# A change to a kernel

A Trainium2 kernel in raw Bass. Each change is traced through the code before it is run; then its result is given, and at the end why.

## The inputs

From the reference program:

~~~python
kernel_name = 'mk_vit_tower_cls_d4_tok_img768_r4_d547cc'
~~~

The reference program's inputs, by name, type and shape:

~~~text
x: float32 [8, 3, 128, 128]
cls_tok: float32 [1, 1, 192]
L0_tok_w_patch: float32 [768, 192]
L0_tok_b_patch: float32 [192]
L0_tok_g1: float32 [192]
L0_tok_beta1: float32 [192]
L0_tok_w_qkv: float32 [192, 2304]
L0_tok_w_out: float32 [768, 192]
L0_tok_b_out: float32 [192]
L0_tok_g2: float32 [192]
L0_tok_beta2: float32 [192]
L0_tok_w_ff1: float32 [192, 768]
L0_tok_b_ff1: float32 [768]
L0_tok_w_ff2: float32 [768, 192]
L0_tok_b_ff2: float32 [192]
L0_attn_Wq: float32 [192, 768]
L0_attn_Wk: float32 [192, 768]
L0_attn_Wv: float32 [192, 384]
L0_attn_Wg: float32 [192, 384]
L0_attn_Wo: float32 [384, 192]
L0_attn_gn_weight: float32 [384]
L0_attn_gn_bias: float32 [384]
L0_ffn_router_w: float32 [16, 192]
L0_ffn_w1: float32 [192, 3072]
L0_ffn_w2: float32 [3072, 192]
L1_attn_W_Q: float32 [12, 192, 64]
L1_attn_b_Q: float32 [12, 64]
L1_attn_W_K: float32 [12, 192, 64]
L1_attn_b_K: float32 [12, 64]
L1_attn_W_V: float32 [12, 192, 64]
L1_attn_b_V: float32 [12, 64]
L1_attn_W_O: float32 [12, 64, 192]
L1_attn_b_O: float32 [192]
L1_ffn_router_w: float32 [192, 8]
L1_ffn_w1: float32 [8, 192, 768]
L1_ffn_w2: float32 [8, 768, 192]
L2_attn_w_qkv: float32 [576, 192]
L2_attn_b_qkv: float32 [576]
L2_attn_w_proj: float32 [192, 192]
L2_attn_b_proj: float32 [192]
L2_ffn_fc1_w: float32 [768, 192]
L2_ffn_fc1_b: float32 [768]
L2_ffn_fc2_w: float32 [192, 768]
L2_ffn_fc2_b: float32 [192]
L2_ffn_gate_pair: float32 [6, 2, 192]
L2_ffn_atom_in_w: float32 [5, 768, 192]
L2_ffn_atom_in_b: float32 [5, 768]
L2_ffn_atom_out_w: float32 [5, 192, 768]
L2_ffn_atom_out_b: float32 [5, 192]
L2_ffn_balance_bias: float32 [6, 2]
L3_attn_w_q: float32 [8, 192, 96]
L3_attn_w_k: float32 [8, 192, 96]
L3_attn_w_v: float32 [8, 192, 96]
L3_attn_w_o: float32 [8, 96, 192]
L3_attn_rel_emb: float32 [8, 199, 96, 1]
L3_ffn_slots: float32 [64, 192]
L3_ffn_scale: float32 [64]
L3_ffn_fc1_weight: float32 [64, 192, 768]
L3_ffn_fc1_bias: float32 [64, 768]
L3_ffn_fc2_weight: float32 [64, 768, 192]
L3_ffn_fc2_bias: float32 [64, 192]
L3_ffn_norm_weight: float32 [192]
~~~

## The kernel

This version passes the check below. Parts that the changes do not touch are left out, as marked.

~~~python
from contextlib import ExitStack
import numpy as np
import concourse.bass as bass
from concourse import mybir
F32 = mybir.dt.float32
BF16 = mybir.dt.bfloat16
F32R = mybir.dt.float32r
I32 = mybir.dt.int32
ALU = mybir.AluOpType
ACT = mybir.ActivationFunctionType
AX = mybir.AxisListType
B = 8
PATCHES = 64
T = PATCHES + 1
N = B * T
HALF = N // 2
D = 192
KC, KP = 2, 96
MLP = 768
HC = MLP // 128
SLOTS = 64
EPS = 1e-5
WARM = 8
E0, E1, ATOMS, NCLS = 16, 8, 5, 6
WIDTHS0 = [128] * 8 + [256] * 8
NC_TOK = NCLS * B
# ... lines 27 to 35 left out
RESIDENT = dict(
    ones=128, ident=128, group_ones=128,
# ... lines 38 to 53 left out
    at, out = 0, {}
# ... lines 55 to 61 left out
        self.sem, self.base, self.total = sem, 0, 0
    def take(self, total):
        part = Signal(self.sem)
        part.base, part.total = self.base, total
        self.base += total
        return part
    def at(self, n):
        assert 1 <= n <= self.total, (n, self.total)
        return self.sem, self.base + n
class Order:
    def __init__(self, sem):
        self.sem, self.n = sem, 0
# ... lines 74 to 101 left out
def norm_stage(e, gamma=None, beta=None, split=True):
# ... lines 103 to 112 left out
    hi, lo = (t[:, :, :].rearrange("p k (u n) -> p k u n", u=2) for t in (e.xn_hi, e.xn_lo))
# ... lines 114 to 130 left out
    def vector(dve):
        def low_half(u):
            dve.wait_ge(*high.at(u + 1))
            dve.tensor_tensor(lo[:, :, u, :], xn[:, :, u, :], hi[:, :, u, :], ALU.subtract).then_inc(low.sem, 1)
# ... lines 135 to 155 left out
    def scalar(act):
# ... lines 157 to 164 left out
        for u in range(parts):
            act.wait_ge(*xn_ready.at(u + 1))
            act.activation(hi[:, :, u, :], xn[:, :, u, :], ACT.Copy).then_inc(high.sem, 1)
    e.add(tensor=tensor, vector=vector, scalar=scalar)
def project_stage(e, units, ready, first=None):
# ... lines 170 to 173 left out
    def tensor(pe):
        def product(i, u):
            rows, parts, _, _ = units[i]
# ... lines 177 to 194 left out
    def scalar(act):
        for i in range(0, n, 2):
            rows, _, dst, bias = units[i]
# ... lines 198 to 200 left out
    def vector(dve):
        for i in range(1, n, 2):
            rows, _, dst, bias = units[i]
            dve.wait_ge(*ps_ready.at(i + 1))
            src = e.ps[0:rows, 2 * (i % 4):2 * (i % 4) + 2, 0:HALF]
            if bias is None:
                dve.tensor_copy(halves(dst), src).then_inc(by_dve.sem, 1)
            else:
                dve.tensor_scalar(halves(dst), src, bias, None, ALU.add).then_inc(by_dve.sem, 1)
    e.add(tensor=tensor, scalar=scalar, vector=vector)
def split_weights(e, weights, ready):
    n = len(weights)
    high_ready, low_ready = e.sig["ffn_up_hi"].take(n), e.sig["ffn_up_lo"].take(n)
    before = e.h_ready
    def part(half, i):
        rows = weights[i].shape[2]
# ... lines 217 to 220 left out
    def high(act, i):
        act.activation(part(e.down_high, i), weights[i], ACT.Copy).then_inc(high_ready.sem, 1)
# ... lines 223 to 238 left out
    def products(pe, i, u, dst):
        wh, wl = part(e.down_high, i), part(e.down_low, i)
        for k in range(KC):
            xh, xl = e.xn_hi[:, k, u * HALF:(u + 1) * HALF], e.xn_lo[:, k, u * HALF:(u + 1) * HALF]
            for m, (w, x) in enumerate(((wh, xh), (wh, xl), (wl, xh))):
                last = pe.matmul(dst, w[:, k, :], x, start=(k == 0 and m == 0), stop=(k == KC - 1 and m == 2))
# ... lines 245 to 247 left out
    e.add(scalar=first_scalar)
    return v
def project_split_stage(e, v, units):
# ... lines 251 to 270 left out
    def scalar(act):
        for i in range(n):
            act.wait_ge(*ps_ready.at(i + 1))
            if i % 2 == 0:
                act.activation(halves(units[i][1]), banks(i), ACT.Copy).then_inc(by_act.sem, 1)
# ... lines 276 to 281 left out
    e.add(tensor=tensor, scalar=scalar, gpsimd=v.gpsimd, vector=vector)
def rotate_stage(e, v, units, perm, ready):
    n = len(units)
    split_ready = e.split_ready
    sig = lambda name: e.sig["rot_" + name].take(n)
    x_ps, x_sb, x_hi, x_lo = sig("ps"), sig("x"), e.sig["ffn_hid_hi"].take(n), e.sig["ffn_hid_lo"].take(n)
    swapped, cosed, sined, turned = sig("swapped"), sig("cosed"), sig("sined"), sig("turned")
    perm_ready = e.sig["rot_perm"].take(1)
    e.rotated = turned.at(n)
# ... lines 291 to 322 left out
    def scalar(act):
        for i in range(n):
# ... lines 325 to 332 left out
            act.activation(xh[:, i % 2, :], x[:, i % 2, :], ACT.Copy).then_inc(x_hi.sem, 1)
# ... lines 334 to 337 left out
    def cos_gpsimd(pool, i):
        pool.wait_ge(*x_sb.at(i + 1))
        if i >= 2:
            pool.wait_ge(*turned.at(i - 1))
# ... lines 342 to 345 left out
    def vector(dve):
# ... lines 347 to 352 left out
        for i in range(n):
# ... lines 354 to 356 left out
            if i >= 1:
                dve.wait_ge(*turned.at(i))
# ... lines 359 to 364 left out
            dve.tensor_tensor(units[i][3], xcos[:, i % 2, :], xsin[:, :], ALU.add).then_inc(turned.sem, 1)
    v.after_low = cos_gpsimd
    e.add(tensor=tensor, scalar=scalar, gpsimd=gpsimd, vector=vector)
def attention_stage(e, kind, wv, ready, q_of, k_of, heads, dv, scale, t0=0, b_v=None, causal=None, bias=None,
# ... lines 369 to 379 left out
    z_ready, p_ready = e.sig["att_z"].take(soft), e.sig["att_p"].take(soft)
# ... lines 381 to 383 left out
    if kind == "softmax":
        s_read = z_ready
# ... lines 386 to 399 left out
    def tensor(pe):
# ... lines 401 to 421 left out
        def turn(b):
# ... lines 423 to 425 left out
            for i in range(hh):
                for par in range(2):
                    last = pe.transpose(e.ps[0:tn, 4 + par, i * tn:(i + 1) * tn],
                                        z[0:tn, b % 2, par, i * tn:(i + 1) * tn], e.ident[0:tn, 0:tn])
            last.then_inc(pt_ps.sem, 1)
        def outputs(b):
# ... lines 432 to 435 left out
            for i in range(hh):
                for par in range(2):
                    h = 2 * i + par
                    rows = slice(64 * par, 64 * par + 64) if paired else slice(0, dv)
                    last = pe.matmul(e.ps[rows, 6 + par, i * tn:(i + 1) * tn], vb[0:tn, b % 2, h * dv:(h + 1) * dv],
# ... lines 441 to 451 left out
    def scalar(act):
        def values(b):
# ... lines 454 to 456 left out
            src = e.ps[0:tn, 2:2 + vg, 0:384]
            dst = vb[0:tn, b % 2, 0:vw].rearrange("p (g n) -> p g n", g=vg)
            act.activation(dst, src, ACT.Copy).then_inc(v_sb.sem, 1)
        def turned(b):
# ... lines 461 to 463 left out
            act.activation(pt[0:tn, b % 2, :, 0:hh * tn], e.ps[0:tn, 4:6, 0:hh * tn], ACT.Copy)\
               .then_inc(pt_sb.sem, 1)
        for i in range(B + lag):
            if i >= lag and not retention:
                turned(i - lag)
            if i < B:
                values(i)
                if not retention:
                    act.wait_ge(*z_ready.at(i + 1))
# ... lines 473 to 482 left out
    def vector(dve):
        def before(b):
            dve.wait_ge(*s_ps.at(b + 1))
            src = e.ps[0:tn, 0:2, 0:hh * tn]
            if retention:
                if b >= 2:
                    dve.wait_ge(*o_ps.at(b - 1))
                dve.tensor_tensor(pt[0:tn, b % 2, :, 0:hh * tn], src, mask, ALU.mult).then_inc(s_read.sem, 1)
# ... lines 491 to 493 left out
            if kind == "softmax":
                src4 = src.rearrange("p u (h n) -> p u h n", n=tn)
                e.dve_order.settle(dve, dve.tensor_reduce(e.mx[0:tn, :, 0:hh], src4, AX.X, ALU.max))
                dve.tensor_tensor(zv(b), src4, bc(e.mx[0:tn, :, 0:hh], b), ALU.subtract).then_inc(z_ready.sem, 1)
                return
            if kind == "causal":
                for par in range(2):
                    last = dve.scalar_tensor_tensor(
                        out=zv(b)[:, par], in0=src[:, par].rearrange("p (h n) -> p h n", n=tn),
# ... lines 503 to 509 left out
            else:
                for par in range(2):
                    last = dve.scalar_tensor_tensor(out=z[0:tn, b % 2, par, 0:hh * tn], in0=src[:, par],
# ... lines 513 to 516 left out
            dve.tensor_tensor(zv(b), zv(b), bc(e.mx[0:tn, :, 0:hh], b), ALU.subtract).then_inc(z_ready.sem, 1)
# ... lines 518 to 522 left out
        def outputs(b):
            dve.wait_ge(*o_ps.at(b + 1))
            for par in range(2):
                src = (e.ps[64 * par:64 * par + 64, 6 + par, 0:hh * tn] if paired
                       else e.ps[0:dv, 6 + par, 0:hh * tn]).rearrange("p (h n) -> p h n", n=tn)
                dst = (e.oT[64 * par:64 * par + 64, 0:hh, cols(b)] if paired
                       else e.oT[0:dv, par:2 * hh:2, cols(b)])
                if b_v is None:
                    last = dve.tensor_copy(dst, src)
                else:
                    own = b_v[64 * par:64 * par + 64, :].unsqueeze(2).to_broadcast([64, hh, tn])
                    last = dve.tensor_tensor(dst, src, own, ALU.add)
# ... lines 535 to 545 left out
    e.add(tensor=tensor, scalar=scalar, gpsimd=gpsimd, vector=vector)
# ... lines 547 to 557 left out
    e.add(tensor=tensor, vector=lambda dve: add_halves(e, dve, ps_ready, added, 4, bias))
    e.h_ready, e.h_half = [added.at(2)], [added.at(1)]
def ffn_stage(e, first, entries, func, bias=None, out_bias=None, expert_of=None, ready=(), add=None, beside=None):
    n = entries * HC
    sig = lambda name, count=n: e.sig["ffn_" + name].take(count)
    up_ps, acted, down, out = sig("up"), sig("act"), sig("down", n - 1), sig("out", 2)
# ... lines 564 to 567 left out
    for i in range(entries):
        e.up_used.append(up_ps.at(HC * (i + 1)))
        e.down_used.append(down.at(HC * (i + 1)) if i < entries - 1 else out.at(2))
    split_ready = e.split_ready
    def up_w(c):
        w = e.w_up[:, (first + c // HC) % RING, :].rearrange("p (k n) -> p k n", k=KC)
        return w[:, :, 128 * (c % HC):128 * (c % HC) + 128]
    def down_w(c):
        return e.w_down[:, (first + c // HC) % RING, D * (c % HC):D * (c % HC) + D]
# ... lines 577 to 582 left out
    def load(eng, loaded, c):
        if c % HC == 0:
            entry = first + c // HC
            eng.wait_ge(loaded[entry % RING], 16 * (entry // RING + 1))
    def tensor(pe):
# ... lines 588 to 595 left out
        def dn(c):
# ... lines 597 to 607 left out
            if c < n - 1:
                last.then_inc(down.sem, 1)
# ... lines 610 to 625 left out
    def scalar(act):
        def high_up(c):
# ... lines 628 to 630 left out
            act.activation(up_half(e.up_high, c), up_w(c), ACT.Copy).then_inc(up_hi.sem, 1)
        for c in range(min(3, n)):
            high_up(c)
        for c in range(n + 1):
            if c < n:
                act.wait_ge(*up_ps.at(c + 1))
                if c >= 4:
                    act.wait_ge(*down.at(c - 3))
                act.activation(halves(hid(c)), e.ps[:, 2 * (c % 2):2 * (c % 2) + 2, 0:HALF], func,
                               bias=0.0 if bias is None else bias[:, c:c + 1]).then_inc(acted.sem, 1)
            if c >= 1:
                act.wait_ge(*gated.at(c))
                act.activation(e.hid_high[:, (c - 1) % 4, :], hid(c - 1), ACT.Copy).then_inc(hid_hi.sem, 1)
# ... lines 644 to 656 left out
    def vector(dve):
        def high_down(c):
            load(dve, e.down_loaded, c)
            if c >= 4:
                dve.wait_ge(*down.at(c - 3))
# ... lines 662 to 681 left out
    e.add(tensor=tensor, scalar=scalar, gpsimd=gpsimd, vector=vector)
    e.h_ready, e.h_half = ([added.at(1)], None) if add else ([added.at(2)], [added.at(1)])
def router_stage(e, router, experts, topk):
    lg_ps, z_ready, p_ready = e.sig["rt_ps"].take(1), e.sig["att_z"].take(1), e.sig["att_p"].take(1)
    g_ready = e.sig["rt_g"].take(1)
    turned, hi_ready, lo_ready = e.sig["rt_turned"].take(1), e.sig["rt_hi"].take(1), e.sig["rt_lo"].take(1)
# ... lines 688 to 695 left out
    lg = e.ps[0:T, 0, 0:B * experts].rearrange("p (b x) -> p b x", b=B)
    def bc(ap):
        return ap.unsqueeze(2).to_broadcast([T, B, experts])
    def tensor(pe):
        pe.wait_ge(*xn_ready)
        for b in range(B):
            for k in range(KC):
                last = pe.matmul(lg[:, b, :], e.xn[:, k, b * T:(b + 1) * T],
# ... lines 704 to 706 left out
        for b in range(B):
            last = pe.matmul(e.ps[0:experts, 6 + b // 4, (b % 4) * T:(b % 4 + 1) * T], pv[:, b, :],
                             e.ident[0:T, 0:T], start=True, stop=True)
        last.then_inc(turned.sem, 1)
# ... lines 711 to 721 left out
    def scalar(act):
        act.wait_ge(*z_ready.at(1))
        act.activation(pv, pv, ACT.Exp).then_inc(p_ready.sem, 1)
        for x in range(0, experts, 2):
            act.wait_ge(*rep_ps.at(x + 1))
            act.activation(halves(e.gates[:, x, :]), e.ps[:, 2 * (x % 4):2 * (x % 4) + 2, 0:HALF], ACT.Copy)\
               .then_inc(by_act.sem, 1)
    def vector(dve):
        dve.wait_ge(*lg_ps.at(1))
        e.dve_order.settle(dve, dve.tensor_reduce(sm[:, :], lg, AX.X, ALU.max))
        dve.tensor_tensor(pv, lg, bc(sm[:, :]), ALU.subtract).then_inc(z_ready.sem, 1)
# ... lines 733 to 746 left out
        dve.wait_ge(*turned.at(1))
        src = e.ps[0:experts, 6:8, 0:HALF]
        dve.tensor_copy(halves(gt[0]), src).then_inc(hi_ready.sem, 1)
        dve.wait_ge(*hi_ready.at(1))
        dve.tensor_tensor(halves(gt[1]), src, halves(gt[0]), ALU.subtract)\
# ... lines 752 to 756 left out
    e.add(tensor=tensor, scalar=scalar, vector=vector)
def build(nc, a, scratch, out):
    e = Env()
    e.scratch = scratch
    with ExitStack() as ctx:
# ... lines 762 to 773 left out
        def field(name, rows=128):
            at, n = res_at[name]
            return res[0:rows, at:at + n]
        def packed(stage, name, rows=128):
            at, n = pack_at[stage][0][name]
            return pack_buf[("tok", "ret", "rope", "quant", "rel").index(stage) % 2][0:rows, at:at + n]
        e.field, e.packed = field, packed
        e.ones, e.ident = field("ones"), field("ident")
        w_up = sb("w_up", [128, RING, KC * MLP])
        e.w_up = w_up[0:KP, :, :]
        e.w_down = sb("w_down", [128, RING, HC * D])
# ... lines 785 to 793 left out
        big = [sb(n, [128, 8, N]) for n in ("q_or_gates", "k_or_gates")]
        e.hid_high, e.hid_low = over(("hid_high", [128, 4, N]), ("hid_low", [128, 4, N]))
        big.append(sb("o_or_patches", [128, 8, N]))
        e.qT, e.kT, e.oT = big
        e.big = big
# ... lines 799 to 801 left out
        def part_of(buf):
            def part(at, rows, shape):
# ... lines 804 to 807 left out
                return buf[0:rows, at:at + n].rearrange(f"p ({names}) -> p {names}",
# ... lines 809 to 831 left out
        e.ps = ctx.enter_context(nc.psum_tensor("ps", [128, 8, 512], F32))
# ... lines 833 to 838 left out
        e.sig = {n: Signal(sem(n)) for n in names}
# ... lines 840 to 849 left out
        def add(**k):
            for name, f in k.items():
                progs[name].append(f)
        e.add = add
        e.a = a
        e.nc = nc
        e.sem = sem
# ... lines 857 to 862 left out
        def first_vector(dve):
            e.dve_order.settle(dve, dve.memset(e.eps[:, :], EPS))
            dve.wait_ge(e.res_loaded, 16)
            dve.tensor_copy(e.one_hot[:, :], e.ident[0:E0, 0:E0])
# ... lines 867 to 870 left out
        add(scalar=first_scalar, vector=first_vector, tensor=first_tensor, gpsimd=first_gpsimd)
# ... lines 872 to 926 left out
    e.add(scalar=scalar)
def kc(ap, width):
    return lambda k, lo=0, hi=width: ap[:, k * width + lo:k * width + hi]
# ... lines 930 to 943 left out
def stage_tok_attn(e):
# ... lines 945 to 948 left out
    project_split_stage(e, v, [(128, dst[:, c, :]) for dst in (e.qT, e.kT) for c in range(6)])
# ... lines 950 to 959 left out
    def add(dve, added):
        for j in range(KC):
            last = dve.scalar_tensor_tensor(
                out=halves(e.h[:, j, :]), in0=e.ps[0:KP, 4 + 2 * j:6 + 2 * j, 0:HALF],
                scalar=e.field("tok_b_ff2")[0:KP, j:j + 1], in1=halves(e.h[:, j, :]), op0=ALU.add, op1=ALU.add)
        e.dve_order.settle(dve, last)
        hv = e.h[:, :, :].rearrange("p k (b t) -> p k b t", t=T)
        dve.tensor_copy(hv[:, :, :, 0], e.field("cls", KP).unsqueeze(2).to_broadcast([KP, KC, B]))\
           .then_inc(added.sem, 1)
    ffn_stage(e, ENTRY_TOK, 1, ACT.Gelu, e.field("tok_b_ff1"), add=add)
def stage_retention(e):
    pk = lambda n, rows=128: e.packed("ret", n, rows)
# ... lines 972 to 976 left out
    rotate_stage(e, v, [(None, pk("cos_" + n), pk("sin_" + n), dst[:, c, :])
                        for n, dst in (("q", e.qT), ("k", e.kT)) for c in range(6)], pk("perm"), [loaded])
# ... lines 979 to 1021 left out
    def scalar(act):
# ... lines 1023 to 1025 left out
        act.activation(mean[:, :], e.ps[:, 7, 0:G], ACT.Sqrt, bias=e.eps[:, :], scale=1.0 / (64 * T))\
# ... lines 1027 to 1030 left out
    e.add(tensor=tensor, scalar=scalar, vector=vector)
# ... lines 1032 to 1034 left out
def gates_view(e):
    class G:
        def __getitem__(self, key):
            p, x, t = key
            return e.big[x // 8][p, x % 8, t]
# ... lines 1040 to 1048 left out
def stage_rope_attn(e):
    pk = lambda n, rows=128: e.packed("rope", n, rows)
# ... lines 1051 to 1055 left out
    rotate_stage(e, v, [(e.field(bn)[:, c:c + 1], pk("cos"), pk("sin"), dst[:, c, :])
                        for bn, dst in (("b_q", e.qT), ("b_k", e.kT)) for c in range(6)], pk("perm"), [loaded])
# ... lines 1058 to 1063 left out
def rel_bias(e):
    summed = e.sig["rb_sum"].take(1)
# ... lines 1066 to 1077 left out
def stage_moe1(e):
# ... lines 1079 to 1090 left out
    ffn_stage(e, ENTRY_MOE1, E1, ACT.Gelu, expert_of=lambda c: c // HC, ready=e.gated, beside=beside)
    e.add(scalar=bias_write)
# ... lines 1093 to 1095 left out
def quant_weights(e):
# ... lines 1097 to 1099 left out
    at = [e.pack_at["quant"][1]]
    def ints(rows, n):
        lo = at[0]
        at[0] += n // 2
        return spare[0:rows, lo:lo + n // 2].bitcast(BF16)
# ... lines 1105 to 1113 left out
    def step(dve, n):
        if n == 0:
            dve.wait_ge(e.pack_loaded[1], 32)
            dve.tensor_copy(v.ident16, e.ident)
# ... lines 1118 to 1120 left out
        do = lambda ins: e.dve_order.settle(dve, ins)
        do(dve.tensor_reduce(scale, w, AX.X, ALU.max, apply_absolute_value=True))
        do(dve.tensor_scalar(scale, scale, 1.0 / QMAX, EPS_Q, ALU.mult, ALU.max))
        do(dve.reciprocal(inverse, scale))
        do(dve.tensor_scalar(w, w, inverse, ROUND, ALU.mult, ALU.add))
        last = dve.tensor_scalar(w_int, w, ROUND, QMAX, ALU.subtract, ALU.min)
# ... lines 1127 to 1130 left out
def stage_quant(e):
# ... lines 1132 to 1134 left out
    x_int = e.big[0][0:KP, 6, :].bitcast(BF16)
    qkv16 = e.big[1][:, 3:8, :].rearrange("p c n -> p (c n)").bitcast(BF16)[:, 0:9 * N]\
        .rearrange("p (c n) -> p c n", c=9)
    ctx16 = qkv16[:, 0:PADC, :]
    raw = lambda c: (e.big[0][:, c, :] if c < 6 else e.big[1][:, c - 6, :])
    ctx = e.big[2][:, 0:PADC, :]
# ... lines 1141 to 1169 left out
    def w_scalar(act):
        act.wait_ge(*wT_ps.at(1))
        for b in range(3):
            n = min(1024, 2 * 9 * 128 - 1024 * b)
            act.activation(wT[:, 1024 * b:1024 * b + n], ps16(4 + b)[0:KP, 0:n], ACT.Copy)
        act.wait_ge(*wT_ps.at(2))
        act.activation(wpT, ps16(7)[:, 0:PADC * D], ACT.Copy).then_inc(wT_sb.sem, 1)
    norm_stage(e, split=False)
    x_ready = e.xn_ready
    e.add(tensor=w_tensor, scalar=w_scalar)
    e.add(scalar=e.bias_read)
# ... lines 1181 to 1201 left out
    e.add(vector=x_vector, gpsimd=peak_gpsimd(1))
# ... lines 1203 to 1261 left out
    e.add(tensor=proj_tensor, scalar=proj_scalar)
    e.add(vector=r_vector, scalar=r_scalar, gpsimd=peak_gpsimd(2))
# ... lines 1264 to 1266 left out
    spare_rows = e.big[0][0:T, 0:3, :].rearrange("p c n -> p (c n)")
# ... lines 1268 to 1318 left out
    def scalar(act):
        def values(b):
# ... lines 1321 to 1323 left out
            act.activation(v16[:, 384 * (b % 2):384 * (b % 2) + 384], ps16(4)[0:T, 0:384], ACT.Copy)\
# ... lines 1325 to 1328 left out
        for b in range(B):
# ... lines 1330 to 1332 left out
            act.activation(e16, bufs(b)[2], ACT.Copy).then_inc(sg["e16"].sem, 1)
# ... lines 1334 to 1336 left out
            act.activation(eT.rearrange("p (i n) -> p i n", i=12),
                           ps16(5)[0:T, 0:792].rearrange("p (i n) -> p i n", i=12)[:, :, 0:T], ACT.Copy)\
               .then_inc(sg["eT_sb"].sem, 1)
            act.wait_ge(*sg["o_ps"].at(b + 1))
            act.activation(ctx[:, :, b * T:b * T + T], e.ps[:, 6, 0:PADC * T].rearrange("p (c n) -> p c n", c=PADC),
                           ACT.Copy).then_inc(sg["o_sb"].sem, 1)
# ... lines 1343 to 1411 left out
    e.add(tensor=tensor, scalar=scalar, gpsimd=gpsimd, vector=vector)
# ... lines 1413 to 1443 left out
    e.add(vector=c_vector, gpsimd=peak_gpsimd(3), tensor=c_tensor)
    e.h_ready, e.h_half = [added.at(1)], None
    e.pack_b_free = e.h_ready
def stage_routes(e):
    norm_stage(e)
    x_ready = e.xn_ready
    R = 2
    part = e.part_of(e.big[1][:, :, :].rearrange("p c n -> p (c n)"))
    do = lambda dve, ins: e.dve_order.settle(dve, ins)
    cl = part(1600, KP, [KC, NCLS, B])
    prod = part(1700, KP, [KC, R, NCLS, B])
    c2 = part(1900, KP, [KC, NC_TOK])
    gw = e.field("gate_pair", KP).rearrange("p (k r n) -> p k r n", k=KC, r=R)
    gw2 = part(2000, KP, [KC, R * NCLS])
    lens = part(2030, 128, [NC_TOK + R * NCLS])
    lg = part(2100, 128, [R, NCLS, B])
    m = part(2200, 128, [NCLS, B])
    gate = part(2300, 128, [R, NCLS, B])
    H = [part(2400 + 288 * r, 128, [HC, NCLS, B]) for r in range(R)]
    pre = [part(3000 + 288 * i, 128, [HC, NCLS, B]) for i in range(2)]
    res = [part(3600 + 96 * r, KP, [KC, NCLS, B]) for r in range(R)]
    hv = e.h[:, :, :].rearrange("p k (b t) -> p k t b", t=T)
    xv = e.xn[:, :, :].rearrange("p k (b t) -> p k t b", t=T)
    sq_ready, dots, lens_ready = e.sig["g_sq"].take(1), e.sig["g_dots"].take(1), e.sig["g_lens"].take(1)
    z_ready, p_ready = e.sig["att_z"].take(1), e.sig["att_p"].take(1)
    def g_tensor(pe):
# ... lines 1470 to 1481 stand in the diff
        dve.wait_ge(*x_ready)
        do(dve, dve.tensor_copy(cl, xv[:, :, 0:NCLS, :]))
        for k in range(KC):
            dve.tensor_tensor(prod[:, k], cl[:, k].unsqueeze(1).to_broadcast([KP, R, NCLS, B]),
                              gw[:, k].unsqueeze(3).to_broadcast([KP, R, NCLS, B]), ALU.mult)
# ... lines 1487 to 1499 stand in the diff
        both = lambda ap: ap.unsqueeze(1).to_broadcast([128, R, NCLS, B])
        dve.tensor_tensor(lg, lg, both(m), ALU.subtract).then_inc(z_ready.sem, 1)
        dve.wait_ge(*p_ready.at(1))
        do(dve, dve.tensor_tensor(m, lg[:, 0], lg[:, 1], ALU.add))
        do(dve, dve.reciprocal(m, m))
        do(dve, dve.tensor_tensor(lg, lg, both(m), ALU.mult))
# ... lines 1506 to 1512 stand in the diff
                hp = e.h[:, j, u * HALF:(u + 1) * HALF].rearrange("p (b t) -> p b t", t=T)[:, :, NCLS:]
                last = dve.scalar_tensor_tensor(
                    out=hp, in0=e.ps[0:KP, 4 + 2 * j + u, 0:HALF].rearrange("p (b t) -> p b t", t=T)[:, :, NCLS:],
# ... lines 1516 to 1525 stand in the diff
        for a in range(ATOMS):
            entry = ENTRY_ATOM + a
            pe.wait_ge(e.up_loaded[entry % RING], 16 * (entry // RING + 1))
            if a >= 2:
                pe.wait_ge(*pre_ready.at(a - 1))
            w = e.w_up[:, entry % RING, :].rearrange("p (k n) -> p k n", k=KC)
            for c in range(HC):
                for k in range(KC):
                    last = pe.matmul(e.ps[:, a % 2, NC_TOK * c:NC_TOK * c + NC_TOK], w[:, k, 128 * c:128 * c + 128],
                                     cl[:, k].rearrange("p n b -> p (n b)"), start=(k == 0), stop=(k == KC - 1))
            last.then_inc(up.sem, 1)
        pe.wait_ge(*acted.at(ATOMS))
        for a in range(ATOMS):
            entry = ENTRY_ATOM + a
# ... lines 1540 to 1557 stand in the diff
            dve.wait_ge(*up.at(a + 1))
            if a >= 2:
                dve.wait_ge(*acted.at(a - 1))
            dve.tensor_tensor(pre[a % 2].rearrange("p c n b -> p c (n b)"),
# ... lines 1562 to 1568 stand in the diff
                                      ob[:, r].unsqueeze(3).to_broadcast([KP, KC, NCLS, B]), ALU.add))
            do(dve, dve.tensor_tensor(res[r], res[r], gate[0:KP, r].unsqueeze(1).to_broadcast([KP, KC, NCLS, B]),
                                      ALU.mult))
        do(dve, dve.tensor_tensor(res[0], res[0], res[1], ALU.add))
        dve.tensor_tensor(hv[:, :, 0:NCLS, :], hv[:, :, 0:NCLS, :], res[0], ALU.add).then_inc(added.sem, 1)
    e.add(tensor=tensor, scalar=scalar, vector=vector)
    e.h_ready, e.h_half = [added.at(1)], None
def stage_rel_attn(e):
    bias = e.zf[0:T, :, 0:4 * T]
    flipped, bias_sb = e.sig["rb_flip"].take(1), e.sig["rb_sb"].take(1)
    h_before = e.h_ready
    def b_vector(dve):
        dve.wait_ge(*flipped.at(1))
        for u in range(2):
            for par in range(2):
                last = dve.tensor_copy(bias[:, par, 2 * u * T:2 * u * T + 2 * T].rearrange("p (h n) -> p h n", n=T),
                                       e.ps[0:T, 4 + u, 0:HALF].rearrange("p (h n) -> p h n", n=T)[:, par:4:2, :])
# ... lines 1586 to 1595 left out
    e.add(vector=b_vector, tensor=b_tensor)
# ... lines 1597 to 1600 left out
    project_split_stage(e, v, [(96, dst[0:96, h, :]) for dst in (e.qT, e.kT) for h in range(8)])
# ... lines 1602 to 1607 left out
def stage_slots(e):
    norm_stage(e, split=False)
    do = lambda dve, ins: e.dve_order.settle(dve, ins)
    S = SLOTS
    xr, tok = e.big[0][0:KP, 0:2, :], e.big[0][0:KP, 2:4, :]
    ytop, ybot = e.big[0][:, 4, 0:S * B], e.big[0][:, 5, 0:S * B // 2]
    y2 = e.big[0][0:KP, 6:8, 0:S * B].rearrange("p k (s b) -> p k s b", b=B)
    disp = e.big[1][0:S, 0, :].rearrange("p (b t) -> p b t", b=B)
    comb = e.big[1][0:T, 1, 0:S * B].rearrange("p (b s) -> p b s", b=B)
    dispT = e.big[1][0:T, 2, 0:S * B].rearrange("p (b s) -> p b s", b=B)
    combT = e.big[1][0:S, 3, :].rearrange("p (b t) -> p b t", b=B)
    xrow = e.big[1][0:T, 4:7, :].rearrange("p c n -> p (c n)")[:, 0:B * D]
    yrow = e.big[2][0:S, 0:3, :].rearrange("p c n -> p (c n)")[:, 0:B * D]
    rms = e.big[1][0:KP, 7, :]
# ... lines 1622 to 1624 left out
    names = "sl2 sln slr slt_ps slt_sb ms_sq ms_ps ms_std xr l_sq l_ps l_n tok rows lg_ps w t_ps t_sb y_ps y_sb".split()
# ... lines 1626 to 1628 left out
    def ones_sum(pe, src, bank):
        for u in range(2):
            for k in range(KC):
                last = pe.matmul(e.ps[0:KP, bank + u, 0:HALF], e.ones[0:KP, 0:KP], halves(src[:, k, :])[:, u, :],
                                 start=(k == 0), stop=(k == KC - 1))
        return last
    def tensor(pe):
        pe.wait_ge(*s["slr"].at(1))
        for k in range(KC):
            last = pe.transpose(e.ps[0:KP, 7, k * S:k * S + S], sl[:, k * KP:(k + 1) * KP], e.ident[0:S, 0:S])
# ... lines 1639 to 1655 left out
        for b in range(B):
            for k in range(KC):
                last = pe.transpose(e.ps[0:T, 4 + b // 2, (b % 2) * D + k * KP:(b % 2) * D + k * KP + KP],
                                    xr[:, k, b * T:b * T + T], e.ident[0:KP, 0:KP])
        last.then_inc(s["rows"].sem, 1)
        pe.wait_ge(*s["w"].at(1))
        for b in range(B):
            pe.transpose(e.ps[0:T, 3, b * S:b * S + S], disp[:, b, :], e.ident[0:S, 0:S])
        for b in range(B):
            last = pe.transpose(e.ps[0:S, b // 4, (b % 4) * T:(b % 4) * T + T], comb[:, b, :], e.ident[0:T, 0:T])
        last.then_inc(s["t_ps"].sem, 1)
        pe.wait_ge(*s["t_sb"].at(1))
        for lo, m in ((0, 128), (128, 64)):
            for b in range(B):
                last = pe.matmul(e.ps[0:m, 4 + lo // 128, b * S:b * S + S], xrow[:, b * D + lo:b * D + lo + m],
                                 dispT[:, b, :], start=True, stop=True)
        last.then_inc(s["y_ps"].sem, 1)
    def scalar(act):
        act.wait_ge(*s["sl2"].at(1))
        act.activation(sn[:, 1:2], sn[:, 0:1], ACT.Sqrt).then_inc(s["sln"].sem, 1)
# ... lines 1676 to 1681 left out
        act.activation(halves(e.std[:, :]), e.ps[0:KP, 2:4, 0:HALF], ACT.Sqrt).then_inc(s["l_n"].sem, 1)
        act.wait_ge(*s["ms_ps"].at(1))
        act.activation(halves(rms), e.ps[0:KP, 0:2, 0:HALF], ACT.Sqrt, bias=e.eps[0:KP, :], scale=1.0 / D)\
# ... lines 1685 to 1688 left out
    def vector(dve):
        slots = e.field("slots", S)
        do(dve, dve.tensor_tensor(sl2[:, :], slots, slots, ALU.mult))
        dve.tensor_reduce(sn[:, 0:1], sl2[:, :], AX.X, ALU.add).then_inc(s["sl2"].sem, 1)
        dve.wait_ge(*s["sln"].at(1))
        do(dve, dve.tensor_scalar(sn[:, 1:2], sn[:, 1:2], 1e-5, None, ALU.max))
        do(dve, dve.reciprocal(sn[:, 1:2], sn[:, 1:2]))
# ... lines 1696 to 1702 left out
        do(dve, dve.scalar_tensor_tensor(out=e.std[:, :], in0=rms, scalar=1e-5, in1=e.std[:, :], op0=ALU.mult,
                                         op1=ALU.max))
        do(dve, dve.reciprocal(e.std[:, :], e.std[:, :]))
        for dst, scale, ready in ((tok, e.std[:, :], "tok"), (xr, rms, "xr")):
            if ready == "xr":
                do(dve, dve.reciprocal(rms, rms))
            for k in range(KC):
                last = dve.scalar_tensor_tensor(out=dst[:, k, :], in0=e.xn[:, k, :],
# ... lines 1711 to 1717 left out
        do(dve, dve.tensor_reduce(md.rearrange("p (u b) -> p u b", u=2), lgd, AX.X, ALU.max))
        do(dve, dve.tensor_reduce(mc, lgc, AX.X, ALU.max))
# ... lines 1720 to 1723 left out
        dve.wait_ge(*s["rows"].at(1))
        dve.tensor_copy(xrow.rearrange("p (q n) -> p q n", q=4), e.ps[0:T, 4:8, 0:2 * D])
        dve.wait_ge(*s["p"].at(1))
        do(dve, dve.tensor_reduce(sd, disp, AX.X, ALU.add))
        do(dve, dve.tensor_reduce(sc, comb, AX.X, ALU.add))
        do(dve, dve.reciprocal(sd, sd))
        do(dve, dve.reciprocal(sc, sc))
# ... lines 1731 to 1741 left out
    e.add(tensor=tensor, scalar=scalar, vector=vector)
# ... lines 1743 to 1745 left out
    sig = {n: e.sig["sl_" + n] for n in "stat up h turn1 pre act down y turn2 out".split()}
    place = e.slot_places
    b1 = e.field("slot_b1").rearrange("p (c s) -> p c s", c=HC)
    b2 = e.field("slot_b2", KP).rearrange("p (k s) -> p k s", k=KC)
    stat = e.part(600, 128, [2, 6, GR])
    gel = e.part(1000, 128, [2, GS, HC, GR])
    preb = e.part(2600, 128, [2, HC * GR])
# ... lines 1753 to 1763 left out
    def slot_gpsimd(pool):
# ... lines 1765 to 1770 left out
        def body(i, final):
            for v in range(2):
# ... lines 1773 to 1777 left out
                for half in range(2):
                    rows = slice(64 * half, 64 * half + 64)
                    pool.wait_ge(sig["stat"].sem, 3 * g + half + 1)
                    pool.tensor_copy(strided(f[rows], GS * GR + half * B, [48, 2], [1, B]),
                                     ybot[rows, bass.ds(g * 2 * B, 2 * B)].rearrange("p (u b) -> p u b", b=B))\
# ... lines 1783 to 1785 left out
    def slot_tensor(pe):
# ... lines 1787 to 1798 left out
        def turn1(i, v):
# ... lines 1800 to 1802 left out
            for c in range(HC):
                last = pe.matmul(e.ps[:, 4, GR * c:GR * c + GR], hrow[:, v, 128 * c:128 * c + 128],
                                 e.ident[0:GR, 0:GR], start=True, stop=True)
            last.then_inc(sig["turn1"].sem, 1)
        def dn(i, v):
# ... lines 1808 to 1810 left out
            for p in range(2):
                pe.wait_ge(e.slot_loaded[4 * v + 2 + p], 16 * (i + 1))
                w = place[4 * v + 2 + p].rearrange("p (u c n) -> p u c n", u=2, c=HC)
                for u in range(2):
                    for c in range(HC):
                        last = pe.matmul(e.ps[0:GR, 5 + v, 0:D], gel[:, v, 2 * p + u, c, :], w[:, u, c, :],
                                         start=(p == 0 and u == 0 and c == 0), stop=(p == 1 and u == 1 and c == HC - 1))
                last.then_inc(sig["down"].sem, 1)
        def turn2(i, v):
# ... lines 1820 to 1822 left out
            for k in range(KC):
                last = pe.matmul(e.ps[0:KP, 7, GR * k:GR * k + GR], yo[:, v, KP * k:KP * k + KP],
                                 e.ident[0:GR, 0:GR], start=True, stop=True)
# ... lines 1826 to 1844 left out
    def slot_scalar(act):
        def body(i, final):
            for v in range(2):
# ... lines 1848 to 1850 left out
                act.activation(hrow[:, v].rearrange("p (n m) -> p n m", n=2), e.ps[0:GR, 2 * v:2 * v + 2, 0:384],
                               ACT.Copy).then_inc(sig["h"].sem, 1)
                act.wait_ge(sig["pre"].sem, g + 1)
                since(act, sig["down"], 2 * g - 2)
                out = strided(gel[:, v].rearrange("p u c r -> p (u c r)"), 0, [GR, HC], [HC * GR + B, GS], [1, B])
                act.activation(out, preb[:, v].rearrange("p (c u b) -> p c u b", c=HC, u=GS), ACT.Gelu)\
# ... lines 1857 to 1859 left out
    def slot_vector(dve):
        def out(i, v):
# ... lines 1862 to 1864 left out
            dve.tensor_tensor(e.big[0][0:KP, 6:8, bass.ds(g * GR, GR)].rearrange("p k (u b) -> p k u b", b=B),
                              e.ps[0:KP, 7, 0:KC * GR].rearrange("p (k u b) -> p k u b", k=KC, b=B), bias, ALU.add)\
               .then_inc(sig["out"].sem, 1)
        def body(i, final):
            for v in range(2):
# ... lines 1870 to 1872 left out
                bias = b1[:, :, bass.ds(g * GS, GS)].unsqueeze(3).to_broadcast([128, HC, GS, B])
                dve.tensor_tensor(preb[:, v].rearrange("p (c u b) -> p c u b", c=HC, u=GS),
                                  e.ps[:, 4, 0:HC * GR].rearrange("p (c u b) -> p c u b", c=HC, u=GS), bias, ALU.add)\
# ... lines 1876 to 1880 left out
                dve.wait_ge(sig["down"].sem, 2 * g + 2)
# ... lines 1882 to 1885 left out
    def slot_sync(sp):
# ... lines 1887 to 1898 left out
        with sp.Fori(0, GROUPS // 2 - 1) as i:
            for v in range(2):
                for p in range(4):
                    n = 4 * v + p
                    sp.wait_ge(sig["up" if p < 2 else "down"].sem, 2 * (2 * i + v) + p % 2 + 1)
                    sp.dma_start(place[n], e.a["slot_w"][8 * (i + 1) + n]).then_inc(e.slot_loaded[n], 16)
    e.add(gpsimd=slot_gpsimd, tensor=slot_tensor, scalar=slot_scalar, vector=slot_vector, sync=slot_sync)
    turned, rows_sb = e.sig["so_yr_ps"].take(1), e.sig["so_yr_sb"].take(1)
    out_ps, added = e.sig["out_ps"].take(1), e.sig["h_ready"].take(1)
    def o_tensor(pe):
        pe.wait_ge(e.sig["sl_out"].sem, GROUPS)
        for b in range(B):
            for k in range(KC):
                last = pe.transpose(e.ps[0:S, b // 2, (b % 2) * D + k * KP:(b % 2) * D + k * KP + KP],
                                    y2[:, k, :, b], e.ident[0:KP, 0:KP])
        last.then_inc(turned.sem, 1)
        pe.wait_ge(*rows_sb.at(1))
        for j in range(KC):
            for b in range(B):
                last = pe.matmul(e.ps[0:KP, 4 + 2 * j + b // 4, (b % 4) * T:(b % 4) * T + T],
                                 yrow[:, b * D + j * KP:b * D + j * KP + KP], combT[:, b, :], start=True, stop=True)
        last.then_inc(out_ps.sem, 1)
    def o_vector(dve):
        dve.wait_ge(*turned.at(1))
        dve.tensor_copy(yrow.rearrange("p (q n) -> p q n", q=4), e.ps[0:S, 0:4, 0:2 * D]).then_inc(rows_sb.sem, 1)
        dve.wait_ge(*out_ps.at(1))
        for j in range(KC):
            last = dve.tensor_tensor(halves(e.h[:, j, :]), e.ps[0:KP, 4 + 2 * j:6 + 2 * j, 0:HALF],
                                     halves(e.h[:, j, :]), ALU.add)
        last.then_inc(added.sem, 1)
    e.add(tensor=o_tensor, vector=o_vector)
    e.h_ready, e.h_half = [added.at(1)], None
# ... lines 1931 to 1937 stand in the diff
ALL_STAGES = [stage_embed, stage_tok_attn, stage_tok_ffn, stage_retention, stage_moe0, stage_rope_attn, stage_moe1,
              stage_quant, stage_routes, stage_rel_attn, stage_slots]
def pack_fields(fields, values):
    at, n = offsets(fields)
    out = np.zeros((128, n), np.float32)
    for name, v in values.items():
        lo, width = at[name]
        v = v.reshape(v.shape[0], -1)
        assert v.shape[1] == width, (name, v.shape, width)
        out[0:v.shape[0], lo:lo + width] = v
    assert set(values) == set(fields), set(fields) ^ set(values)
    return out
def constant_tables():
    f = np.float32
    pos = np.arange(T, dtype=f)
    half = 64
    inv = f(1.0) / f(10000.0) ** (np.arange(half, dtype=f) / f(half))
# ... lines 1955 to 1975 left out
    c["group_ones"] = np.kron(np.eye(2, dtype=f), np.ones((64, 64), f))
    return c
def host_layout(i):
    i = {k: np.asarray(v) for k, v in i.items()}
    c = constant_tables()
    def rows(w, p=KP):
# ... lines 1982 to 1992 left out
    dst = np.array([[r, l] for l in (0, 1, 2) for r in (3, 4)])
# ... lines 1994 to 1996 left out
    a["resident"] = pack_fields(RESIDENT, dict(
        ones=np.ones((128, 128)), ident=np.eye(128), group_ones=c["group_ones"],
# ... lines 1999 to 2003 left out
        router0=rows(i["L0_ffn_router_w"].T), b_q=col(i["L1_attn_b_Q"][:, rope].reshape(-1), 128),
        b_k=col(i["L1_attn_b_K"][:, rope].reshape(-1), 128), b_o=col(i["L1_attn_b_O"], KP),
        router1=rows(i["L1_ffn_router_w"]), b_qkv=col(padded_b.reshape(-1), 128),
# ... lines 2007 to 2009 left out
        atom_in_b=i["L2_ffn_atom_in_b"].reshape(ATOMS, HC, 128).transpose(2, 0, 1),
        atom_out_b=i["L2_ffn_atom_out_b"][dst].reshape(NCLS, 2, KC, KP).transpose(3, 1, 2, 0),
        norm_w=col(i["L3_ffn_norm_weight"], KP), slots=i["L3_ffn_slots"], slot_scale=i["L3_ffn_scale"][:, None],
        slot_b1=i["L3_ffn_fc1_bias"].reshape(SLOTS, HC, 128).transpose(2, 1, 0),
        slot_b2=i["L3_ffn_fc2_bias"].reshape(SLOTS, KC, KP).transpose(2, 1, 0)))
    wqkv = i["L0_tok_w_qkv"]
    a["pack_tok"] = pack_fields(PACKS["tok"], dict(
        w_patch=rows(i["L0_tok_w_patch"], 128), wq=rows(wqkv[:, 0:768]), wk=rows(wqkv[:, 768:1536]),
        wv=rows(wqkv[:, 1536:]), wo=rows(i["L0_tok_w_out"], 128)))
    a["pack_ret"] = pack_fields(PACKS["ret"], dict(
        wq=rows(i["L0_attn_Wq"]), wk=rows(i["L0_attn_Wk"]), wv=rows(i["L0_attn_Wv"]), wg=rows(i["L0_attn_Wg"]),
        wo=rows(i["L0_attn_Wo"], 128), cos_q=c["cos_q"], sin_q=c["sin_q"], cos_k=c["cos_k"], sin_k=c["sin_k"],
        mask=c["mask"], perm=c["swap64"]))
    a["pack_rope"] = pack_fields(PACKS["rope"], dict(
        wq=rows(heads(i["L1_attn_W_Q"][:, :, rope])), wk=rows(heads(i["L1_attn_W_K"][:, :, rope])),
        wv=rows(heads(i["L1_attn_W_V"])), wo=rows(i["L1_attn_W_O"].reshape(768, D), 128),
        b_v=col(i["L1_attn_b_V"].reshape(-1), 128), cos=c["cos"], sin=c["sin"],
        causal=c["causal"], perm=c["swap32"]))
    a["pack_quant"] = pack_fields(PACKS["quant"], dict(
        w_qkv=rows(padded.reshape(9 * 128, D), 128), w_proj=rows(padded_p.reshape(D, 384))))
    a["pack_rel"] = pack_fields(PACKS["rel"], dict(
        wq=rows(heads(i["L3_attn_w_q"])), wk=rows(heads(i["L3_attn_w_k"])), wv=rows(heads(i["L3_attn_w_v"])),
# ... lines 2032 to 2035 left out
    a["patches"] = np.ascontiguousarray(rows(full.reshape(768, N), 128))
# ... lines 2037 to 2040 left out
    a["ffn_up"] = np.stack([rows(w).reshape(KP, KC * MLP) for w in ups])
    a["ffn_down"] = np.stack([rows(w, 128).reshape(128, HC * D) for w in downs])
# ... lines 2043 to 2045 left out
    down = i["L3_ffn_fc2_weight"].reshape(SLOTS // 2, 2, HC, 128, D).transpose(0, 3, 1, 2, 4)
    a["slot_w"] = np.stack([up.reshape(-1, 2, 128, UNIT), down.reshape(-1, 2, 128, UNIT)], axis=1)\
# ... lines 2048 to 2059 left out
    got = r.results[0]["out"]
    return np.ascontiguousarray(got.transpose(2, 1, 0).reshape(B, T, D))
~~~

## The check

Each version is built for the chip and then run in the instruction-level simulator with its race detector on. The run must end, and the outputs must be finite and agree with the reference within bounds. A version can fail by a data race, a semaphore race, a deadlock, NaN or inf, wrong values, a read of memory that it has not written, or a refusal by the build. The simulator fills memory that was never written with NaN and refuses most reads of bytes that still belong to an earlier tile.

## Change 1, to the kernel above

~~~diff
--- before.py
+++ after.py
@@ -1470,12 +1470,11 @@
         pe.wait_ge(*sq_ready.at(1))
         for src, lo, n in ((prod.rearrange("p k r n b -> p k (r n b)"), 0, 96), (c2, 96, 48), (gw2, 144, 12)):
             for k in range(KC):
-                last = pe.matmul(e.ps[:, 0, lo:lo + n], e.ones[0:KP, :], src[:, k, :], start=(k == 0), stop=(k == KC - 1))
+                last = pe.matmul(e.ps[:, 2, lo:lo + n], e.ones[0:KP, :], src[:, k, :], start=(k == 0), stop=(k == KC - 1))
         last.then_inc(dots.sem, 1)
-        pe.wait_ge(*z_ready.at(1))
     def g_scalar(act):
         act.wait_ge(*dots.at(1))
-        act.activation(lens, e.ps[:, 0, 96:156], ACT.Sqrt).then_inc(lens_ready.sem, 1)
+        act.activation(lens, e.ps[:, 2, 96:156], ACT.Sqrt).then_inc(lens_ready.sem, 1)
         act.wait_ge(*z_ready.at(1))
         act.activation(lg, lg, ACT.Exp).then_inc(p_ready.sem, 1)
     def g_vector(dve):
@@ -1487,13 +1486,14 @@
         dve.tensor_tensor(gw2, gw.rearrange("p k r n -> p k (r n)"), gw.rearrange("p k r n -> p k (r n)"), ALU.mult)
         clf = cl.rearrange("p k n b -> p k (n b)")
         dve.tensor_tensor(c2, clf, clf, ALU.mult).then_inc(sq_ready.sem, 1)
+    def gate_vector(dve):
         dve.wait_ge(*lens_ready.at(1))
         do(dve, dve.tensor_scalar(lens, lens, 1e-12, None, ALU.max))
         do(dve, dve.reciprocal(lens, lens))
         cn = lens[:, 0:NC_TOK].rearrange("p (n b) -> p n b", b=B).unsqueeze(1).to_broadcast([128, R, NCLS, B])
         wn = lens[:, NC_TOK:].rearrange("p (r n) -> p r n", r=R).unsqueeze(3).to_broadcast([128, R, NCLS, B])
         bal = e.field("balance").rearrange("p (r n) -> p r n", r=R).unsqueeze(3).to_broadcast([128, R, NCLS, B])
-        do(dve, dve.tensor_tensor(lg, e.ps[:, 0, 0:96].rearrange("p (r n b) -> p r n b", r=R, b=B), cn, ALU.mult))
+        do(dve, dve.tensor_tensor(lg, e.ps[:, 2, 0:96].rearrange("p (r n b) -> p r n b", r=R, b=B), cn, ALU.mult))
         do(dve, dve.tensor_tensor(lg, lg, wn, ALU.mult))
         do(dve, dve.tensor_tensor(lg, lg, bal, ALU.add))
         do(dve, dve.tensor_tensor(m, lg[:, 0], lg[:, 1], ALU.max))
@@ -1506,7 +1506,7 @@
         do(dve, dve.tensor_tensor(gate[:, 0], lg[:, 0], lg[:, 1], ALU.is_ge))
         do(dve, dve.tensor_scalar(gate[:, 1], gate[:, 0], -1.0, 1.0, ALU.mult, ALU.add))
         do(dve, dve.tensor_tensor(gate, gate, lg, ALU.mult))
-    e.add(tensor=g_tensor, scalar=g_scalar, vector=g_vector)
+    e.add(vector=g_vector)
     def add_patches(dve, added):
         for j in range(KC):
             for u in range(2):
@@ -1516,10 +1516,15 @@
                     scalar=e.field("fc2_b", KP)[:, j:j + 1], in1=hp, op0=ALU.add, op1=ALU.add)
         last.then_inc(added.sem, 1)
     ffn_stage(e, ENTRY_FC, 1, ACT.Gelu, e.field("fc1_b"), add=add_patches)
+    e.add(tensor=g_tensor, scalar=g_scalar, vector=gate_vector)
     up, pre_ready, acted = e.sig["a_up"].take(ATOMS), e.sig["a_pre"].take(ATOMS), e.sig["a_act"].take(ATOMS)
     down, added = e.sig["a_down"].take(ATOMS), e.sig["h_ready"].take(1)
     e.up_used += [up.at(a + 1) for a in range(ATOMS)]
     e.down_used += [down.at(a + 1) for a in range(ATOMS)]
+    rows_sb, turned = e.sig["a_rows"].take(ATOMS), e.sig["a_turned"].take(1)
+    rows = e.big[0][0:32, 0:2, :].rearrange("p c n -> p (c n)")
+    def count(a):
+        return (2 if a < 3 else 3) * B
     def classes(a):
         return slice(2 * a, 2 * a + 2) if a < 3 else slice(a - 3, NCLS, 2)
     def tensor(pe):
@@ -1540,18 +1545,28 @@
             pe.wait_ge(e.down_loaded[entry % RING], 16 * (entry // RING + 1))
             w = e.w_down[:, entry % RING, :].rearrange("p (c n) -> p c n", c=HC)
             route = 1 if a < 3 else 0
+            for c in range(HC):
+                last = pe.matmul(e.ps[0:count(a), 4 + a // 2, D * (a % 2):D * (a % 2) + D], H[route][:, c, classes(a), :],
+                                 w[:, c, :], start=(c == 0), stop=(c == HC - 1))
+            last.then_inc(down.sem, 1)
+        for a in range(ATOMS):
+            route = 1 if a < 3 else 0
+            pe.wait_ge(*rows_sb.at(a + 1))
             for j in range(KC):
                 dst = e.ps[0:KP, 2 + route, NC_TOK * j:NC_TOK * j + NC_TOK].rearrange("p (n b) -> p n b", b=B)
-                for c in range(HC):
-                    last = pe.matmul(dst[:, classes(a), :], w[:, c, KP * j:KP * j + KP], H[route][:, c, classes(a), :],
-                                     start=(c == 0), stop=(c == HC - 1))
-            last.then_inc(down.sem, 1)
+                last = pe.matmul(dst[:, classes(a), :], rows[0:count(a), a * D + KP * j:a * D + KP * j + KP],
+                                 e.ident[0:count(a), 0:count(a)], start=True, stop=True)
+        last.then_inc(turned.sem, 1)
     def scalar(act):
         for a in range(ATOMS):
             act.wait_ge(*pre_ready.at(a + 1))
             route = 0 if a < 3 else 1
             act.activation(H[route][:, :, classes(a), :], pre[a % 2][:, :, classes(a), :], ACT.Gelu)\
                .then_inc(acted.sem, 1)
+        for a in range(ATOMS):
+            act.wait_ge(*down.at(a + 1))
+            act.activation(rows[0:count(a), a * D:a * D + D], e.ps[0:count(a), 4 + a // 2, D * (a % 2):D * (a % 2) + D],
+                           ACT.Copy).then_inc(rows_sb.sem, 1)
     def vector(dve):
         bias = e.field("atom_in_b").rearrange("p (a c) -> p a c", a=ATOMS)
         for a in range(ATOMS):
@@ -1562,7 +1577,7 @@
                               e.ps[:, a % 2, 0:HC * NC_TOK].rearrange("p (c n) -> p c n", c=HC),
                               bias[:, a].unsqueeze(2).to_broadcast([128, HC, NC_TOK]), ALU.add)\
                .then_inc(pre_ready.sem, 1)
-        dve.wait_ge(*down.at(ATOMS))
+        dve.wait_ge(*turned.at(1))
         ob = e.field("atom_out_b", KP).rearrange("p (r k n) -> p r k n", r=R, k=KC)
         for r in range(R):
             do(dve, dve.tensor_tensor(res[r], e.ps[0:KP, 2 + r, 0:KC * NC_TOK].rearrange("p (k n b) -> p k n b", k=KC, b=B),
@@ -1931,7 +1946,7 @@
 EXTRA_SIGNALS = """gn_sums gn_ps gn_sq gn_silu gn_cent gn_std gn_done
     q_wint q_wt_ps q_wt_sb q_peak q_peaked q_xint q_bint q_ratio q_biased q_q16 q_c16
     q_s_ps q_x q_half q_f2 q_t q_q q_pw q_e q_e16 q_eT_ps q_eT_sb q_v_ps q_v_sb q_o_ps q_o_sb
-    g_sq g_dots g_lens a_up a_pre a_act a_down rb_sum rb_flip rb_sb
+    g_sq g_dots g_lens a_up a_pre a_act a_down a_rows a_turned rb_sum rb_flip rb_sb
     so_sl2 so_sln so_slr so_slt_ps so_slt_sb so_ms_sq so_ms_ps so_ms_std so_xr so_l_sq so_l_ps so_l_n so_tok so_rows
     so_lg_ps so_w so_t_ps so_t_sb so_y_ps so_y_sb so_yr_ps so_yr_sb
     sl_stat sl_up sl_h sl_turn1 sl_pre sl_act sl_down sl_y sl_turn2 sl_out""".split()
~~~

### Trace

1. The hunks, in order.
 - g_tensor moves its three products from PSUM bank 0 to bank 2 and loses `pe.wait_ge(*z_ready.at(1))`. g_scalar reads bank 2.
 - g_vector is cut after `sq_ready`. The rest becomes `gate_vector`, which reads bank 2.
 - Only g_vector is added before ffn_stage.
 - After ffn_stage come `e.add(tensor=g_tensor, scalar=g_scalar, vector=gate_vector)`, signals `a_rows` (5) and `a_turned` (1), the view `rows` in big[0] rows 0:32, and `count(a)`.
 - Atom down products now write rows into banks 4 to 6. A second loop turns them into banks 2 and 3.
 - The scalar engine gains five copies from banks 4 to 6 into `rows`.
 - The vector engine waits for `turned` instead of `down.at(ATOMS)`.
 - Two signal names are added.

2. Queue order. PE runs ffn, g_tensor, atoms. ACT runs ffn, g_scalar, atoms. DVE runs g_vector, ffn vector, gate_vector, atoms. Could a wait cycle form? `sq_ready` is incremented by DVE before its ffn part. `dots` follows on PE, `lens_ready` on ACT, `z_ready` on DVE, `p_ready` on ACT, and then DVE goes on. Each wait's producer stands earlier in this chain, so no cycle appears.

3. SBUF live ranges now span the ffn: prod 1700 to 1892 (2·2·6·8 = 192 columns), c2 1900 to 1996 and gw2 2000 to 2024 of big[1]. Does the ffn overwrite them? cl (1600 to 1696, row 3 of 520 columns) already lived across it, as did gate (2300 to 2396, row 4). prod, c2 and gw2 all lie in row 3 (1560 to 2080), beside cl. A whole-row use by the ffn would also have destroyed cl in the passing version. The placement of hid_high is left out, but those two live values bracket the new ones.

4. Bank 2 at g_tensor's start. The ffn has n = 6 chunks; the activation reads `e.ps[:, 2 * (c % 2):2 * (c % 2) + 2`, so chunk 5 is read from banks 2 and 3. Is that read over? The ACT copy of hid(5) to hid_high waits for `gated.at(6)` and stands behind the activation on ACT. PE's final down product consumes hid_high of chunk 5; its wait line is left out. With that dependency, PE reaches g_tensor only after the bank was read.

5. The removed `z_ready` wait protected DVE's read of bank 0 from the ffn's up products. With the read moved to bank 2, what protects that? Atom up products use `e.ps[:, a % 2`, banks 0 and 1. Bank 2 is next written in the turning loop with route 0 (a = 3, 4), after `rows_sb`. That requires `down`, then `acted.at(ATOMS)`, then `pre_ready`, which DVE gives after gate_vector's settled read. ACT's read of bank 2 precedes `lens_ready`, on which DVE waits. The chain orders all three engines.

6. Banks 4 to 6 before the first down product. add_patches reads banks 4 to 7 on DVE and ends with `last.then_inc(added.sem, 1)`; gate_vector's settled work and the `pre_ready` increments follow. PE stands at `pe.wait_ge(*acted.at(ATOMS))`, which follows all five pre_ready values. The old readers are therefore finished.

7. Shapes. count is 16 for a = 0, 1, 2 and 24 for a = 3, 4. Two classes times 8 give 16; three give 24. The output is [16 or 24, 192] at column 0 or 192, so at most 384 of 512 fp32 columns. H as stationary has free size 16 or 24, the moving w is [128, 192], and the contraction is 128. The stationary with two free dims ([3, 8], class step 2) stays within one partition row; how the builder compares such shapes is not printed. `rows` needs 5·192 = 960 of 1040 columns.

8. Values. The turn gives rows[:, 96 columns].T times a 16 or 24 identity, so dst is [96, 16 or 24] in class-then-batch order, the former content. All rows read by a turn are written by ACT's copy of the same a, with `pe.wait_ge(*rows_sb.at(a + 1))` between. Each of the turning products is a complete group with start and stop, so clearing a bank's bits harms no open sum. DVE's read follows the last turn through `turned`.

9. Accumulation in the down products: a = 0 writes bank 4 columns 0:192, a = 1 bank 4 columns 192:384, a = 2 and 3 bank 5, a = 4 bank 6. The a = 1 start clears bank 4's bits, but group a = 0 is complete and its data stays. The sums are sound in that respect.

10. Can ACT read a bank while PE writes it? PE after atom 0: `last.then_inc(down.sem, 1)`, then at a = 1 only `pe.wait_ge(e.down_loaded[...])` and six products into `e.ps[0:16, 4, 192:384]`. ACT: `act.wait_ge(*down.at(a + 1))` with a = 0 passes at the first increment and reads `e.ps[0:16, 4, 0:192]`. Both are bank 4, partitions 0 to 15, quadrant 0. PE has no wait on `rows_sb` until the second loop, after all five atoms. Nothing orders the ACT copy of atom 0 against the products of atom 1.

11. Do disjoint columns save it? The Trainium skill's page on PSUM says that two engines in the same bank and quadrant at once collide, even on disjoint columns: the hardware does not arbitrate, and the guard must be by bank and quadrant. ACT has finished its five Gelu calls before PE passes `acted.at(ATOMS)`, so ACT is idle at `down` 1 and starts at once, while PE goes on if the atom 1 weights are resident. The same occurs in bank 5: ACT copies a = 2 after `down` 3 while PE writes a = 3 there. Atom 4 alone in bank 6 is clean.

12. Other neighbours. The turning loop writes banks 3 and 2 while ACT reads 4 to 6, so those banks are apart. Atom up in banks 0 and 1 while gate_vector reads bank 2 is apart as well. The old down loop shared banks 2 and 3 among atoms, but its reader waited for `down.at(ATOMS)`; the new reader waits per atom. The printed double-buffered code keeps one pipelined unit per bank, for example `e.ps[:, a % 2` with `pre_ready.at(a - 1)`.

13. Weighing. Values, waits and SBUF bytes hold on the printed lines. The fault is the unordered ACT read and PE write in bank 4 (then bank 5), a PSUM bank conflict. It is reported if the detector judges PSUM by bank; if it judges bytes only, the columns are disjoint and the version would pass. The forecast is a data race, met first at atoms 0 and 1.

Verdict before the run: it fails with a data race (chance of passing: 32 in 100).

### Result

The version was refused by the build.

~~~text
AssertionError: matmul: the stationary operand (lhsT) lowers to [[4160, 128], [16, 3], [1, 8]], which must be a [K, M] pattern with exactly one free dimension (got 3 dims including the partition dim); slice or rearrange lhsT so its free dims merge (the compiler back end: "RHS AP can only have one free dimension")
  line 2073, in kernel: build(nc, a, scratch, out)
  line 903, in build: @block.tensor
  line 906, in _: f(pe)
  line 1549, in tensor: last = pe.matmul(e.ps[0:count(a), 4 + a // 2, D * (a % 2):D * (a % 2) + D], H[route][:, c, classes(a), :],
~~~

## Trying a fix

The build refuses the new down product: its stationary operand is `H[route][:, c, classes(a), :]`. For a = 3 that is H[0], with classes 0, 2, 4: three classes 2·8 = 16 apart and 8 batches, hence [16, 3], [1, 8], which cannot merge. For a < 3 two adjacent classes merge into 16. The old product had H as the moving operand. A repair must make each atom's columns adjacent. Only atoms 3 and 4 read H[0], so the Gelu calls can store class 2l + r at l + 3r. Matching dims are also given to the identity beside `dst`. Steps 10 and 11 show a second slip: the copy of atom 0 shares bank 4 with atom 1's products; separate banks 4 to 7 and 0 remove that conflict.

~~~diff
--- before.py
+++ after.py
@@ -1528,4 +1528,8 @@
     def classes(a):
         return slice(2 * a, 2 * a + 2) if a < 3 else slice(a - 3, NCLS, 2)
+    def stored(a):
+        return slice(a, NCLS, 3) if a < 3 else classes(a)
+    def fetched(a):
+        return classes(a) if a < 3 else slice(3 * (a - 3), 3 * (a - 3) + 3)
     def tensor(pe):
         for a in range(ATOMS):
@@ -1547,5 +1551,5 @@
             route = 1 if a < 3 else 0
             for c in range(HC):
-                last = pe.matmul(e.ps[0:count(a), 4 + a // 2, D * (a % 2):D * (a % 2) + D], H[route][:, c, classes(a), :],
+                last = pe.matmul(e.ps[0:count(a), (4 + a) % 8, 0:D], H[route][:, c, fetched(a), :],
                                  w[:, c, :], start=(c == 0), stop=(c == HC - 1))
             last.then_inc(down.sem, 1)
@@ -1556,5 +1560,6 @@
                 dst = e.ps[0:KP, 2 + route, NC_TOK * j:NC_TOK * j + NC_TOK].rearrange("p (n b) -> p n b", b=B)
                 last = pe.matmul(dst[:, classes(a), :], rows[0:count(a), a * D + KP * j:a * D + KP * j + KP],
-                                 e.ident[0:count(a), 0:count(a)], start=True, stop=True)
+                                 e.ident[0:count(a), 0:count(a)].rearrange("p (n b) -> p n b", b=B),
+                                 start=True, stop=True)
         last.then_inc(turned.sem, 1)
     def scalar(act):
@@ -1562,9 +1567,9 @@
             act.wait_ge(*pre_ready.at(a + 1))
             route = 0 if a < 3 else 1
-            act.activation(H[route][:, :, classes(a), :], pre[a % 2][:, :, classes(a), :], ACT.Gelu)\
+            act.activation(H[route][:, :, stored(a), :], pre[a % 2][:, :, classes(a), :], ACT.Gelu)\
                .then_inc(acted.sem, 1)
         for a in range(ATOMS):
             act.wait_ge(*down.at(a + 1))
-            act.activation(rows[0:count(a), a * D:a * D + D], e.ps[0:count(a), 4 + a // 2, D * (a % 2):D * (a % 2) + D],
+            act.activation(rows[0:count(a), a * D:a * D + D], e.ps[0:count(a), (4 + a) % 8, 0:D],
                            ACT.Copy).then_inc(rows_sb.sem, 1)
     def vector(dve):
~~~

Atoms 3 and 4 now read H[0] positions 0:3 and 3:6, each one run of 24, and the three writers fill all six positions. Bank 0 is free by then: its last read precedes `acted.at(ATOMS)`, and bank 7's readers are finished too. The remaining risk is a fault outside these lines that the refusal hid, likely in the spans across the ffn whose left-out lines cannot be checked. Success is more likely than not. Chance of passing: 80 in 100.

The patched version passed the check.

The run confirms that adjacent classes in H[0] satisfy the build and that values and order hold in the check; the patched version was not run on a chip. The patch cures the fault and keeps each atom's copy beside later down products. It gives up the natural class order of H[0]. The separate banks and the rearranged identity were not tested alone. Adjacent columns were one way, not something a repair "must" have: the message asks only for free dims that merge into one, and H back in the moving slot would meet it too, at the cost of the new operand order.

## Why change 1 failed

The deciding rule comes from the build's message: a stationary operand must lower to exactly one free dimension. Before the change the stationary operand was `w[:, c, KP * j:KP * j + KP]`, which has one, and H stood in the moving slot, where its strided slice passed. That operand order protected the product.

On a chip. The build refuses this version, so no program exists and nothing reaches a chip.

The trace in hindsight. Step 7 missed the refusal, though its numbers are right. It formed the very pattern, "stationary with two free dims ([3, 8], class step 2)", then let it go with "stays within one partition row; how the builder compares such shapes is not printed". Legality in the stationary slot was assumed, not tested. Printed stationary operands of the passing kernel, such as `hrow[:, v, 128 * c:128 * c + 128]`, keep one free dim, which was reason enough to doubt the new slice.

Step 13 then forecast a data race and, for a detector that judges bytes only, that "the version would pass". Both are false, because a refusal by the build precedes any run.

The conflict of steps 10 and 11, ACT copying from bank 4 while PE writes bank 4, was never tested: no run had that layout past the build. By the Trainium skill's page on PSUM the concern stands. The patched version does not have it, since `(4 + a) % 8` gives each atom its own bank.

To carry over. When a change gives a matmul a new stationary operand, write out its [step, count] pairs for every kind of slice that the loop takes, and see whether the free dims merge into one: here a class slice with step 2 leaves two that do not merge, which the build refuses in lhsT but accepted in the moving operand before the change.
